# A change to a kernel

A Trainium2 kernel in raw Bass. Each change is traced through the code before it is run; then its result is given, and at the end why.

## The inputs

From the reference program:

~~~python
kernel_name = 'mk_xattn_ffn_d2_seqx_r4_1d6c0f'
~~~

The reference program's inputs, by name, type and shape:

~~~text
x: float32 [16, 128, 256]
ctx_1024: float32 [16, 128, 256]
fside_Bx16xSxS2_0: float32 [16, 16, 128, 128]
fside_SxS2_0: float32 [128, 128]
mask_BxS2_bf0: bool [16, 128]
mask_SxS2_bk0: bool [128, 128]
L0_xattn_Wq: float32 [256, 256]
L0_xattn_bq: float32 [256]
L0_xattn_Wk: float32 [256, 256]
L0_xattn_bk: float32 [256]
L0_xattn_Wv: float32 [256, 256]
L0_xattn_bv: float32 [256]
L0_xattn_Wo: float32 [256, 256]
L0_xattn_bo: float32 [256]
L0_ffn_gate_w: float32 [14, 256]
L0_ffn_w1: float32 [14, 256, 512]
L0_ffn_b1: float32 [14, 512]
L0_ffn_w2: float32 [14, 512, 256]
L0_ffn_b2: float32 [14, 256]
L1_xattn_Wq: float32 [256, 256]
L1_xattn_Wk: float32 [256, 256]
L1_xattn_Wv: float32 [256, 256]
L1_xattn_Wo: float32 [256, 256]
L1_ffn_Wfc_s: float32 [256, 1024]
L1_ffn_bfc_s: float32 [1024]
L1_ffn_Wproj_s: float32 [1024, 256]
L1_ffn_bproj_s: float32 [256]
L1_ffn_Wr: float32 [256, 8]
L1_ffn_Wfc: float32 [8, 256, 1024]
L1_ffn_bfc: float32 [8, 1024]
L1_ffn_Wproj: float32 [8, 1024, 256]
L1_ffn_bproj: float32 [8, 256]
~~~

## The kernel

This version passes the check below. Parts that the changes do not touch are left out, as marked.

~~~python
from contextlib import ExitStack
import concourse.bass as bass
from concourse import mybir
F32 = mybir.dt.float32
I32 = mybir.dt.int32
U32 = mybir.dt.uint32
U8 = mybir.dt.uint8
ALU = mybir.AluOpType
ACT = mybir.ActivationFunctionType
AX = mybir.AxisListType
P = 128
B = 16
D = 256
# ... lines 14 to 36 left out
def build(nc, a, out):
    with ExitStack() as top:
        top.enter_context(nc.allow_non_contiguous_dma(reason="small tables of the router"))
        names, phase_sems = [0], []
        def sem(name):
            names[0] += 1
            phase_sems.append(nc.alloc_semaphore(f"{name}_{names[0]}"))
            return phase_sems[-1]
# ... lines 45 to 60 left out
        c["before"] = sb("before", [P, P])
# ... lines 62 to 75 left out
        with ExitStack() as keep:
# ... lines 77 to 88 left out
            routing = table(alloc(keep), moe0)
            with ExitStack() as held:
# ... lines 91 to 94 left out
                route_and_project(nc, sem, alloc, a, c, moe0, routing, weights)
                end_phase()
                experts(nc, sem, alloc, c, moe0, routing, weights)
                end_phase()
            shared = shared_weights(nc, alloc(top, "right"), moe1)
            attention1(nc, sem, alloc, a, c, routing, shared, moe1)
            end_phase()
        routing = table(alloc(top), moe1)
        weights = expert_w2(nc, alloc(top), moe1)
        expert_w1(alloc(top), moe1, weights)
        shared_expert(nc, sem, alloc, c, moe1, routing, weights, shared, out)
        end_phase()
        experts(nc, sem, alloc, c, moe1, routing, weights, out)
        end_phase()
def attention0(nc, sem, alloc, a, c, weights, moe):
    E = moe.E
    with ExitStack() as stack:
# ... lines 112 to 145 left out
        bank = [stack.enter_context(nc.psum_tensor(f"attn0_bank{i}", [P, 512], F32)) for i in range(8)]
        S, TE, O, IN, Y = bank[0:4], bank[4], bank[5], bank[6], bank[7]
# ... lines 148 to 159 left out
        in_done, xcT_ready = sem("in_done"), sem("xcT_ready")
        q_done, k_done, v_done = sem("q_done"), sem("k_done"), sem("v_done")
# ... lines 162 to 180 left out
        def has(t):
            return 0 <= t < B
# ... lines 183 to 187 left out
        def _(sp):
# ... lines 189 to 224 left out
            for b in range(2, B):
                sp.wait_ge(in_done, b - 1)
# ... lines 227 to 242 left out
        def _(pool):
            def root(g):
# ... lines 245 to 248 left out
                pool.tensor_tensor(c["nmr"][:, some], nmean[:, some], c["rstd"][:, some], ALU.mult).then_inc(root_step, 1)
            def normed(b):
                pool.wait_ge(root_step, 2 * group_of(b) + 2)
                if b >= 2:
                    pool.wait_ge(in_done, b - 1)
                pool.tensor_scalar(xn[b % 2][:], c["X"][:, b], c["rstd"][:, b:b + 1], c["nmr"][:, b:b + 1],
                                   ALU.mult, ALU.add).then_inc(xn_ready, 1)
            def add_bo(b):
# ... lines 257 to 259 left out
                pool.tensor_tensor(c["X"][:, b], c["X"][:, b], c["bo"][:], ALU.add).then_inc(xb_ready, 1)
            def bias(b, half):
# ... lines 262 to 264 left out
                pool.tensor_tensor(fs[b % 2][:, heads], fs[b % 2][:, heads], bcast(amb[:, b:b + 1], [P, 8, P]),
                                   ALU.add).then_inc(bias_ready[half], 1)
            def layer_norm(b):
                pool.wait_ge(mv_ready, b + 1)
                pool.tensor_scalar(ve[:], mv[b % 2][:, 1:2], EPS, None, ALU.add).then_inc(ve_ready, 1)
# ... lines 270 to 272 left out
                pool.tensor_scalar(nm[:], mv[b % 2][:, 0:1], rs[:], -1.0, ALU.mult, ALU.mult).then_inc(nm_ready, 1)
                pool.wait_ge(nm_ready, b + 1)
                pool.tensor_scalar(c["Hn"][:, b], c["X"][:, b], rs[:], nm[:], ALU.mult, ALU.add).then_inc(h_ready, 1)
# ... lines 276 to 315 left out
        def _(pe):
# ... lines 317 to 340 left out
            def bring(b):
# ... lines 342 to 348 left out
                for i in range(DC):
                    pe.transpose(IN[:, i * P:(i + 1) * P], xn[par][:, i * P:(i + 1) * P], c["ident"][:])
                for i in range(DC):
                    last = pe.transpose(IN[:, (DC + i) * P:(DC + i + 1) * P], ctx_sb[par][:, i * P:(i + 1) * P],
                                        c["ident"][:])
                last.then_inc(in_done, 1)
            def project_q(b):
# ... lines 356 to 358 left out
                for co in range(DC):
                    for ci in range(DC):
                        last = pe.matmul(IN[:, co * P:(co + 1) * P], wq[:, ci, co * P:(co + 1) * P], xcT[b % 2][:, ci],
                                         start=(ci == 0), stop=(ci == DC - 1))
                last.then_inc(q_done, 1)
# ... lines 364 to 450 left out
            def logits(b):
# ... lines 452 to 456 left out
                for i in range(DC):
                    last = pe.matmul(IN[:, 0:E], hT[:, i], wr[:, i], start=(i == 0), stop=(i == DC - 1))
# ... lines 459 to 510 left out
        def _(act):
# ... lines 512 to 520 left out
            def w_out(m):
                act.wait_ge(w_turned, m + 1)
                act.activation(c["WT"][:, m].rearrange("p c o -> p (c o)"), w_bank[m][:], ACT.Copy).then_inc(w_ready, 1)
            def in_out(b):
                act.wait_ge(in_done, b + 1)
                if b >= 2:
                    act.wait_ge(v_done, b - 1)
                act.activation(xcT[b % 2][:].rearrange("p c t -> p (c t)"), IN[:], ACT.Copy).then_inc(xcT_ready, 1)
            def q_out(b):
                act.wait_ge(q_done, b + 1)
# ... lines 531 to 534 left out
                for ch in range(DC):
                    last = act.activation(qT[b % 2][:, ch], IN[:, ch * P:(ch + 1) * P], ACT.Identity,
# ... lines 537 to 545 left out
            def et_out(b, g):
# ... lines 547 to 549 left out
                act.activation(ET[:, HG * g:HG * g + HG].rearrange("p h t -> p (h t)"), TE[:], ACT.Copy
                               ).then_inc(eT_ready[g], 1)
            def h_out(b):
# ... lines 553 to 555 left out
                act.activation(hT[:].rearrange("p c t -> p (c t)"), HT[:, 0:D], ACT.Copy).then_inc(hT_ready, 1)
            w_out(0)
            w_out(1)
            for b in range(-1, B + 3):
# ... lines 560 to 564 left out
                if has(b + 1):
                    in_out(b + 1)
# ... lines 567 to 583 left out
        def _(dve):
            def ln_scales(g):
# ... lines 586 to 595 left out
                dve.tensor_scalar(nmean[:, first:end], c["MV"][:, first:end, 0], -1.0, None, ALU.mult)
                dve.tensor_scalar(c["nmr"][:, first:end], c["MV"][:, first:end, 1], EPS, None, ALU.add).then_inc(var_ready, 1)
            def mask(g):
                first, end = LN_GROUPS[g]
                some = slice(first, end)
                dve.tensor_scalar(amb[:, some], padu[:, some], -BIG, 10.0, ALU.mult, ALU.mult).then_inc(amh_ready, 1)
                dve.wait_ge(amh_ready, g + 2)
                dve.tensor_tensor(amb[:, some], amb[:, some], bcast(amh[:].rearrange("p (o s) -> p o s", o=1), [P, end - first, P]),
                                  ALU.add).then_inc(amb_ready, 1)
            def tables():
                dve.wait_ge(made, 3)
                dve.tensor_reduce(c["side"][:], c["hmask"][:].rearrange("p (r j) -> p j r", j=2), AX.X, ALU.add
# ... lines 608 to 610 left out
                dve.tensor_scalar(c["bqs"][:], table0[:, 0:DC], 0.5 * HD ** -0.5, None, ALU.mult).then_inc(tables_ready, 1)
                dve.tensor_copy(c["gT0"][:].rearrange("p c e -> p (c e)"), table0[:, 64:64 + DC * 14]).then_inc(tables_ready, 1)
            def second_mask():
# ... lines 614 to 616 left out
                dve.tensor_scalar(c["M1"][:], m1f[:], 1.0e9, -1.0e9, ALU.mult, ALU.add)
# ... lines 618 to 621 left out
            def k_out(b):
# ... lines 623 to 627 left out
                for ch in range(DC):
                    last = dve.scalar_tensor_tensor(
# ... lines 630 to 632 left out
                        bcast(c["side"][:].rearrange("p (j o) -> p j o", o=1), [P, 2, P]), ALU.add, ALU.mult)
                last.then_inc(k_ready, 1)
            def v_out(b):
# ... lines 636 to 641 left out
                dve.tensor_tensor(vaug[b % 2][:, :, 0:HD], Y[:, 0:D].rearrange("p (h d) -> p h d", d=HD),
                                  c["bv"][:].rearrange("p (h d) -> p h d", d=HD), ALU.add).then_inc(v_ready, 1)
            def minima(b, g):
# ... lines 645 to 648 left out
                for h in range(HG * g, HG * g + HG):
                    last = dve.tensor_tensor_reduce(U[:, h], scores_of(h), fs[b % 2][:, h],
                                                    -twice, BIG, ALU.add, ALU.min, mn[b % 2][:, h:h + 1])
# ... lines 652 to 663 left out
            def divide(b):
# ... lines 665 to 670 left out
                dve.tensor_tensor(on[:].rearrange("p (h d) -> p h d", d=HD), ob[:, :, 0:HD],
                                  bcast(rz[:].rearrange("p (h o) -> p h o", o=1), [P, H, HD]), ALU.mult
# ... lines 673 to 678 left out
            def residual(b):
                dve.wait_ge(wo_done, b + 1)
                dve.wait_ge(xb_ready, b + 1)
                dve.tensor_tensor(c["X"][:, b], c["X"][:, b], Y[:, 0:D], ALU.add).then_inc(x_ready, 1)
# ... lines 683 to 689 left out
            def logits_out(b):
                dve.wait_ge(lg_done, b + 1)
                dve.tensor_copy(LG[:, b], IN[:, 0:E]).then_inc(lg_ready, 1)
# ... lines 693 to 696 left out
            dve.tensor_scalar(amh[:], amh[:], 0.5, None, ALU.mult).then_inc(amh_ready, 1)
# ... lines 698 to 702 left out
                    o_out(b - 1)
                if has(b - 2):
                    stats(b - 2)
                if has(b + 1):
                    k_out(b + 1)
                if 0 <= b < len(LN_GROUPS) - 2:
                    ln_scales(b + 2)
                if b + 3 in [first for first, end in LN_GROUPS[2:]]:
                    mask(group_of(b + 3))
                if has(b - 1):
                    divide(b - 1)
                if has(b - 3):
                    logits_out(b - 3)
                if b >= 0 and has(b + 1):
                    v_out(b + 1)
                if has(b + 1):
                    minima(b + 1, 0)
                if has(b - 1):
                    turned(b - 1)
                if has(b + 1):
                    minima(b + 1, 1)
                if has(b):
                    et_out(b)
                if has(b + 1):
                    minima(b + 1, 2)
                    minima(b + 1, 3)
                if b == -1:
                    mask(1)
                    v_out(0)
                if b == B:
                    second_mask()
                if b == B + 1:
                    vec1_out()
def attention1(nc, sem, alloc, a, c, routing, shared, moe):
    E = moe.E
    with ExitStack() as stack:
        sb = alloc(stack)
        two, groups = range(2), range(NG)
        y = [sb(f"y{i}", [P, TOPK, D]) for i in range(4)]
        xn = [sb(f"xn{i}", [P, D]) for i in two]
        xT = [sb(f"xT{i}", [P, DC, P]) for i in two]
        qT = [sb(f"qT{i}", [P, DC, P]) for i in two]
        kside = [sb(f"kside{i}", [P, DC, 2, P]) for i in two]
        v_sb = [sb(f"v{i}", [P, D]) for i in two]
        vaug = [sb(f"vaug{i}", [P, H, VW]) for i in two]
        U = sb("U", [P, H, P])
        E_ = sb("E", [P, H, P])
        ET = sb("ET", [P, H, P])
        mn = [sb(f"mn{i}", [P, H]) for i in two]
        oT = sb("oT", [P, NG, P])
        rz = sb("rz", [P, H])
        on = sb("on", [P, D])
        onT = sb("onT", [P, DC, P])
        warm = sb("warm", [P, 1])
        st, sta = sb("st", [P, 6]), sb("sta", [P, 6])
        mv, mva = ([sb(f"{name}{i}", [P, 2]) for i in two] for name in ("mv", "mva"))
        ve, vea = sb("ve", [P, 1]), sb("vea", [P, 1])
        rs, rsa = sb("rs", [P, 1]), sb("rsa", [P, 1])
        nm, nma = sb("nm", [P, 1]), sb("nma", [P, 1])
        hT = sb("hT", [P, DC, P])
        bank = [stack.enter_context(nc.psum_tensor(f"attn1_bank{i}", [P, 512], F32)) for i in range(8)]
        S, TE, O, IN, Y = bank[0:4], bank[4], bank[5], bank[6], bank[7]
        wq, wo = c["WT"][:, 4], c["WT"][:, 7]
        scale = HD ** -0.5
        LG, wr = c["LG1"], c["gT1"]
# ... lines 768 to 774 stand in the diff
        s_done = sem("s_done")
        mn_ready, e_ready, et_done, eT_ready, o_done = (
            [sem(f"{name}{g}") for g in groups] for name in ("mn_ready", "e_ready", "et_done", "eT_ready", "o_done"))
        oT_ready, ob_done = sem("oT_ready"), sem("ob_done")
        rz_ready, on_ready = sem("rz_ready"), sem("on_ready")
        onT_done, onT_ready, wo_done = sem("onT_done"), sem("onT_ready"), sem("wo_done")
        x_ready, st_ready, mv_ready = sem("x_ready"), sem("st_ready"), sem("mv_ready")
        ve_ready, rs_ready, nm_ready, h_ready = sem("ve_ready"), sem("rs_ready"), sem("nm_ready"), sem("h_ready")
        hT_done, hT_ready = sem("hT_done"), sem("hT_ready")
        lg_done, lg_ready = sem("lg_done"), sem("lg_ready")
        block = stack.enter_context(nc.Block(no_gpsimd_drain=True))
        def has(t):
            return 0 <= t < B
        def scores_of(h):
            return S[(h % 8) // 2][:, (2 * (h // 8) + h % 2) * P:(2 * (h // 8) + h % 2 + 1) * P]
        @block.sync
        def _(sp):
            def fetch(b):
                if b >= 4:
                    sp.wait_ge(xadd_ready, b - 3)
                sp.dma_start(y[b % 4][:], token_outputs(c["yg"], b)).then_inc(y_got[b % 4], 16)
            def store_h(b):
                sp.wait_ge(h_ready, b + 1)
                sp.dma_start(token_rows(c["hn"], b), c["Hn"][:, b]).then_inc(c["hn_stored"][1], 16)
            for b in range(4):
                fetch(b)
            sp.wait_ge(kzero_ready, 2)
            for i in two:
                sp.wait_ge(c["kv_stored"][i], 16 * (B // 2))
            for b in range(B):
                par = b % 2
                if b >= 2:
                    sp.wait_ge(s_done, b - 1)
                for m in range(8):
                    rows = slice(HD * m, HD * m + HD)
                    sp.dma_start(kside[par][rows, :, m % 2], c["kv"][b, rows, 0:D].rearrange("p (c s) -> p c s", c=DC)
                                 ).then_inc(k_loaded[par], 16)
                if b >= 2:
                    sp.wait_ge(v_ready, b - 1)
                sp.dma_start(v_sb[par][:], c["kv"][b, :, D:2 * D]).then_inc(v_loaded[par], 16)
                if has(b + 4):
                    fetch(b + 4)
                if has(b - 5):
                    store_h(b - 5)
                if b == 3:
                    load_shared(sp, a, shared)
            for b in range(B - 5, B):
                store_h(b)
        @block.gpsimd
        def _(pool):
            def normed(b):
                pool.wait_ge(mva_ready, b + 1)
                pool.tensor_scalar(vea[:], mva[b % 2][:, 1:2], EPS, None, ALU.add).then_inc(vea_ready, 1)
                pool.wait_ge(vea_ready, b + 1)
                pool.tensor_tensor(rsa[:], vea[:], c["mhalf"][:, 0:1], ALU.pow).then_inc(rsa_ready, 1)
                pool.wait_ge(rsa_ready, b + 1)
                pool.tensor_scalar(nma[:], mva[b % 2][:, 0:1], rsa[:], -1.0, ALU.mult, ALU.mult).then_inc(nma_ready, 1)
                pool.wait_ge(nma_ready, b + 1)
                if b >= 2:
                    pool.wait_ge(in_done, b - 1)
                pool.tensor_scalar(xn[b % 2][:], c["X"][:, b], rsa[:], nma[:], ALU.mult, ALU.add).then_inc(xn_ready, 1)
            def layer_norm(b):
                pool.wait_ge(mv_ready, b + 1)
                pool.tensor_scalar(ve[:], mv[b % 2][:, 1:2], EPS, None, ALU.add).then_inc(ve_ready, 1)
                pool.wait_ge(ve_ready, b + 1)
                pool.tensor_tensor(rs[:], ve[:], c["mhalf"][:, 0:1], ALU.pow).then_inc(rs_ready, 1)
                pool.wait_ge(rs_ready, b + 1)
                pool.tensor_scalar(nm[:], mv[b % 2][:, 0:1], rs[:], -1.0, ALU.mult, ALU.mult).then_inc(nm_ready, 1)
# ... lines 843 to 849 stand in the diff
                pool.tensor_tensor(c["X"][:, b], c["X"][:, b], y1, ALU.add).then_inc(xadd_ready, 1)
            def v_in(b):
                pool.wait_ge(v_loaded[b % 2], 16 * (b // 2) + 16)
                if b >= 2:
                    pool.wait_ge(o_done[3], b - 1)
                else:
                    pool.wait_ge(vones_ready, 2)
                pool.tensor_copy(vaug[b % 2][:, :, 0:HD], v_sb[b % 2][:].rearrange("p (h d) -> p h d", d=HD)
                                 ).then_inc(v_ready, 1)
            for i in two:
                pool.memset(kside[i][:], 0.0).then_inc(kzero_ready, 1)
            for i in two:
                pool.memset(vaug[i][:], 1.0).then_inc(vones_ready, 1)
            for b in range(-3, B + 1):
                if has(b + 2):
                    normed(b + 2)
                if has(b + 3):
                    add_moe(b + 3)
                if has(b - 1):
                    layer_norm(b - 1)
                if has(b + 1):
                    v_in(b + 1)
        @block.tensor
        def _(pe):
            def bring(b):
                pe.wait_ge(xn_ready, b + 1)
                if b >= 4:
                    pe.wait_ge(hT_ready, b - 3)
                elif b >= 1:
                    pe.wait_ge(q_ready, b)
                for i in range(DC):
                    last = pe.transpose(IN[:, i * P:(i + 1) * P], xn[b % 2][:, i * P:(i + 1) * P], c["ident"][:])
                last.then_inc(in_done, 1)
            def project_q(b):
                pe.wait_ge(xT_ready, b + 1)
                for co in range(DC):
                    for ci in range(DC):
                        last = pe.matmul(IN[:, co * P:(co + 1) * P], wq[:, ci, co * P:(co + 1) * P], xT[b % 2][:, ci],
                                         start=(ci == 0), stop=(ci == DC - 1))
                last.then_inc(q_done, 1)
            def scores(b):
                par = b % 2
                pe.wait_ge(q_ready, b + 1)
                pe.wait_ge(k_loaded[par], 16 * 8 * (b // 2 + 1))
                if b >= 1:
                    for g in groups:
                        pe.wait_ge(mn_ready[g], b)
                for ch in range(DC):
                    for r in range(4):
                        rows = slice(32 * r, 32 * r + 32)
                        last = pe.matmul(S[r][:, ch * 2 * P:(ch + 1) * 2 * P], qT[par][rows, ch],
                                         kside[par][rows, ch].rearrange("p j s -> p (j s)"), start=True, stop=True)
                last.then_inc(s_done, 1)
            def turn_e(b, g):
                pe.wait_ge(e_ready[g], b + 1)
                if g >= 1:
                    pe.wait_ge(eT_ready[g - 1], b + 1)
                elif b >= 1:
                    pe.wait_ge(eT_ready[3], b)
                for j in range(HG):
                    last = pe.transpose(TE[:, j * P:(j + 1) * P], E_[:, HG * g + j], c["ident"][:])
                last.then_inc(et_done[g], 1)
            def outputs(b, g):
                if g == 0:
                    pe.wait_ge(v_ready, b + 1)
# ... lines 915 to 921 left out
            def turn_back(b):
                pe.wait_ge(oT_ready, b + 1)
                for g in groups:
                    last = pe.transpose(O[:, g * P:(g + 1) * P], oT[:, g], c["ident"][:])
                last.then_inc(ob_done, 1)
            def turn_out(b):
                pe.wait_ge(on_ready, b + 1)
                if b >= 2:
                    pe.wait_ge(lg_ready, b - 1)
                elif b == 1:
                    pe.wait_ge(x_ready, b)
                for i in range(DC):
                    last = pe.transpose(Y[:, i * P:(i + 1) * P], on[:, i * P:(i + 1) * P], c["ident"][:])
                last.then_inc(onT_done, 1)
            def project_out(b):
                pe.wait_ge(onT_ready, b + 1)
                for ci in range(DC):
                    last = pe.matmul(Y[:, 0:D], onT[:, ci], wo[:, ci], start=(ci == 0), stop=(ci == DC - 1))
                last.then_inc(wo_done, 1)
            def turn_h(b):
                pe.wait_ge(h_ready, b + 1)
                if has(b + 3):
                    pe.wait_ge(q_ready, b + 4)
                else:
                    pe.wait_ge(hT_ready, b)
                for i in range(DC):
                    last = pe.transpose(IN[:, i * P:(i + 1) * P], c["Hn"][:, b, i * P:(i + 1) * P], c["ident"][:])
                last.then_inc(hT_done, 1)
            def logits(b):
                pe.wait_ge(hT_ready, b + 1)
                if has(b + 1):
                    pe.wait_ge(x_ready, b + 2)
                else:
                    pe.wait_ge(lg_ready, b)
                for i in range(DC):
                    last = pe.matmul(Y[:, 0:E], hT[:, i], wr[:, i], start=(i == 0), stop=(i == DC - 1))
                last.then_inc(lg_done, 1)
            for b in range(-1, B + 3):
                if has(b):
                    scores(b)
                if has(b - 2):
                    turn_out(b - 2)
                if has(b - 3):
                    turn_h(b - 3)
                if has(b - 1):
                    turn_e(b - 1, 2)
                if has(b - 2):
                    project_out(b - 2)
                if has(b - 1):
                    turn_e(b - 1, 3)
                if has(b + 1):
                    bring(b + 1)
                if has(b - 1):
                    for g in groups:
                        outputs(b - 1, g)
                if has(b):
                    turn_e(b, 0)
                if has(b - 3):
                    logits(b - 3)
                if has(b + 1):
                    project_q(b + 1)
                if has(b):
                    turn_e(b, 1)
                if has(b - 1):
                    turn_back(b - 1)
# ... lines 987 to 997 stand in the diff
                    act.wait_ge(s_done, b - 1)
                act.activation(qT[b % 2][:].rearrange("p c t -> p (c t)"), IN[:, 0:D], ACT.Copy, scale=scale
                               ).then_inc(q_ready, 1)
            def exps(b, g):
                act.wait_ge(mn_ready[g], b + 1)
                if b >= 1:
                    act.wait_ge(et_done[g], b)
                for h in range(HG * g, HG * g + HG):
                    last = act.activation(E_[:, h], U[:, h], ACT.Exp, bias=mn[b % 2][:, h:h + 1], scale=-1.0)
                last.then_inc(e_ready[g], 1)
            def et_out(b, g):
                act.wait_ge(et_done[g], b + 1)
                if b >= 1:
                    act.wait_ge(o_done[g], b)
                act.activation(ET[:, HG * g:HG * g + HG].rearrange("p h t -> p (h t)"), TE[:], ACT.Copy
                               ).then_inc(eT_ready[g], 1)
            def turned(b):
                act.wait_ge(onT_done, b + 1)
                if b >= 1:
                    act.wait_ge(wo_done, b)
                act.activation(onT[:].rearrange("p c t -> p (c t)"), Y[:, 0:D], ACT.Copy).then_inc(onT_ready, 1)
            def h_out(b):
                act.wait_ge(hT_done, b + 1)
                if b >= 1:
                    act.wait_ge(lg_done, b)
                act.activation(hT[:].rearrange("p c t -> p (c t)"), IN[:, 0:D], ACT.Copy).then_inc(hT_ready, 1)
            for b in range(-1, B + 3):
                if has(b - 1):
                    et_out(b - 1, 0)
                    exps(b - 1, 2)
                if has(b):
                    q_out(b)
                if has(b - 1):
                    et_out(b - 1, 1)
                    exps(b - 1, 3)
                if has(b - 2):
                    turned(b - 2)
                if has(b - 3):
                    h_out(b - 3)
                if has(b - 1):
                    et_out(b - 1, 2)
# ... lines 1039 to 1056 stand in the diff
                dve.wait_ge(sta_ready, b + 1)
                if b >= 2:
                    dve.wait_ge(xn_ready, b - 1)
                dve.bn_aggr(mva[b % 2][:], sta[:]).then_inc(mva_ready, 1)
            def minima(b, g):
                dve.wait_ge(s_done, b + 1)
                if b >= 1:
                    dve.wait_ge(e_ready[g], b)
                for h in range(HG * g, HG * g + HG):
                    last = dve.tensor_tensor_reduce(U[:, h], scores_of(h), c["M1"][:],
                                                    -1.0, BIG, ALU.add, ALU.min, mn[b % 2][:, h:h + 1])
                last.then_inc(mn_ready[g], 1)
            def et_out(b):
                g = NG - 1
                dve.wait_ge(et_done[g], b + 1)
                if b >= 1:
                    dve.wait_ge(o_done[g], b)
                dve.tensor_copy(ET[:, HG * g:HG * g + HG].rearrange("p h t -> p (h t)"), TE[:]).then_inc(eT_ready[g], 1)
            def o_out(b):
                dve.wait_ge(o_done[3], b + 1)
                if b >= 1:
                    dve.wait_ge(ob_done, b)
                dve.tensor_copy(oT[:].rearrange("p g t -> p (g t)"), O[:]).then_inc(oT_ready, 1)
            def divide(b):
                dve.wait_ge(ob_done, b + 1)
                ob = O[:].rearrange("p (h w) -> p h w", w=VW)
                dve.reciprocal(rz[:], ob[:, :, HD]).then_inc(rz_ready, 1)
                dve.wait_ge(rz_ready, b + 1)
                if b >= 1:
                    dve.wait_ge(onT_done, b)
                dve.tensor_tensor(on[:].rearrange("p (h d) -> p h d", d=HD), ob[:, :, 0:HD],
                                  bcast(rz[:].rearrange("p (h o) -> p h o", o=1), [P, H, HD]), ALU.mult
                                  ).then_inc(on_ready, 1)
            def residual(b):
                dve.wait_ge(wo_done, b + 1)
                dve.scalar_tensor_tensor(c["X"][:, b], Y[:, 0:D], c["rowany"][:, 0:1], c["X"][:, b], ALU.mult, ALU.add
                                         ).then_inc(x_ready, 1)
            def stats(b):
                dve.wait_ge(x_ready, b + 1)
                dve.bn_stats(st[:], c["X"][:, b]).then_inc(st_ready, 1)
                dve.wait_ge(st_ready, b + 1)
                if b >= 2:
                    dve.wait_ge(h_ready, b - 1)
                dve.bn_aggr(mv[b % 2][:], st[:]).then_inc(mv_ready, 1)
            def logits_out(b):
                dve.wait_ge(lg_done, b + 1)
                dve.tensor_copy(LG[:, b], Y[:, 0:E]).then_inc(lg_ready, 1)
            for b in range(-3, B + 3):
                if has(b - 1):
                    o_out(b - 1)
                if has(b - 3):
                    logits_out(b - 3)
                if has(b):
                    minima(b, 3)
                if has(b + 3):
                    combine(b + 3)
                if has(b - 1):
                    divide(b - 1)
                if has(b + 2):
                    stats_ahead(b + 2)
                if has(b + 1):
                    minima(b + 1, 0)
# ... lines 1119 to 1124 stand in the diff
                    stats(b - 1)
                if has(b + 1):
                    minima(b + 1, 2)
def at(b):
    return slice(b, b + 1) if isinstance(b, int) else bass.ds(b, 1)
def after(b, n):
    return not isinstance(b, int) or b >= n
def upto(b, n):
    return not isinstance(b, int) or b <= n
def paired(eng, n, step, first=2):
    turns = (n - first - 2) // 2
    for i in range(first):
        step(i, i % 2, i // 2)
    with eng.Fori(0, turns) as i:
        step(i * 2 + first, 0, i + first // 2)
        step(i * 2 + first + 1, 1, i + first // 2)
    for i in range(first + 2 * turns, n):
        step(i, i % 2, i // 2)
def table(keep, moe):
    return {
        "w12": keep("w12", [P, B, TOPK]),
        "src": keep("src", [P, moe.slots], I32),
        "dst": keep("dst", [P, moe.slots], I32),
        "expert": keep("expert", [P, moe.slots], I32),
        "share": keep("share", [P, moe.slots]),
    }
def shared_weights(nc, keep, moe):
    return {
        "w1": keep("w1_shared", [P, DC, moe.F]),
        "w2": keep("w2_shared", [P, moe.FC, D]),
        "bias": keep("bias_shared", [P, D]),
        "loaded": nc.alloc_semaphore("shared_loaded"),
    }
def load_shared(sp, a, shared):
    sp.dma_start(shared["w1"][:], a["L1_ffn_Wfc_s"].rearrange("(c p) f -> p c f", p=P)).then_inc(shared["loaded"], 16)
    sp.dma_start(shared["w2"][:], a["L1_ffn_Wproj_s"].rearrange("(c p) d -> p c d", p=P)).then_inc(shared["loaded"], 16)
    sp.dma_start(shared["bias"][:], bcast(a["L1_ffn_bproj_s"].rearrange("(o d) -> o d", o=1), [P, D])
                 ).then_inc(shared["loaded"], 16)
def expert_w2(nc, keep, moe):
    return {
        "w2": keep("w2", [P, moe.E * moe.FC * D]),
        "b2": keep("b2", [P, moe.E * D]),
        "rows": keep("rows", [P, 2, D]),
        "rows_loaded": [nc.alloc_semaphore(f"rows_loaded{moe.layer}_{i}") for i in range(2)],
        "loaded": nc.alloc_semaphore(f"weights_loaded{moe.layer}"),
        "b2_loaded": nc.alloc_semaphore(f"b2_loaded{moe.layer}"),
    }
def expert_w1(keep, moe, weights):
    weights["w1"] = keep("w1", [P, moe.E * DC * moe.F])
def load_w2(sp, moe, weights, e):
    sp.dma_start(weights["w2"][:, bass.ds(e * (moe.FC * D), moe.FC * D)].rearrange("p (c d) -> p c d", d=D),
                 moe.w2[e].rearrange("(c p) d -> p c d", p=P)).then_inc(weights["loaded"], 16)
def load_w1(sp, moe, weights, e):
    sp.dma_start(weights["w1"][:, e * DC * moe.F:(e + 1) * DC * moe.F].rearrange("p (c f) -> p c f", c=DC),
                 moe.w1[e].rearrange("(c p) f -> p c f", p=P)).then_inc(weights["loaded"], 16)
def load_b2(sp, moe, weights):
    sp.dma_start(weights["b2"][:], bcast(moe.b2.rearrange("e d -> (e d)").rearrange("(o n) -> o n", o=1),
                                         [P, moe.E * D])).then_inc(weights["b2_loaded"], 16)
def route_buffers(sb, moe, weights):
    E, S = moe.E, moe.slots
    spare = weights["rows"][:].rearrange("p i d -> p (i d)") if S * (E - 1) <= 2 * D else sb("cmp", [P, S * (E - 1)])[:]
    r = {
        "cmp": spare[:, 0:S * (E - 1)].rearrange("p (s e) -> p s e", s=S),
        "top8": sb("top8", [P, B, 8]), "ix8": sb("ix8", [P, B, 8], U32), "ixf": sb("ixf", [P, B, TOPK]),
        "hot": [sb(f"hot{j}", [P, B, E]) for j in range(TOPK)], "both": sb("both", [P, B, E]),
# ... lines 1190 to 1201 left out
def route_counters(pool, r, iotas_ready):
    E, S = r["iota_e"].shape[1], r["iota_s"].shape[1]
# ... lines 1204 to 1218 left out
def route_slots(dve, c, moe, routing, r, R, step, iotas_ready, diff_ready, e2_ready, both_ready, ranks_done, start_ready):
    E, S, BE = moe.E, moe.slots, B * moe.E
    two = range(TOPK)
    LG, w12, full = c[f"LG{moe.layer}"], routing["w12"], [P, B, E]
# ... lines 1223 to 1245 left out
    dve.tensor_tensor(both[:], hot[0][:], hot[1][:], ALU.add).then_inc(both_ready, 1)
    dve.wait_ge(e2_ready, 1)
    link(dve.tensor_scalar(den[:], e2[:], 1.0, None, ALU.add))
    link(dve.reciprocal(w12[:, :, 0], den[:]))
    dve.tensor_tensor(w12[:, :, 1], w12[:, :, 0], e2[:], ALU.mult)
# ... lines 1251 to 1255 left out
    for d in (1, 2, 4, 8):
        dve.tensor_copy(to[:, 1:d + 1], src[:, 1:d + 1])
        link(dve.tensor_tensor(to[:, d + 1:], src[:, d + 1:], src[:, 1:B + 1 - d], ALU.add))
# ... lines 1259 to 1261 left out
    link(dve.tensor_reduce(nslot[:], over[:], AX.X, ALU.add))
    link(dve.tensor_copy(first[:, 1:E], nslot[:, 0:E - 1]))
    begin, spare, d = first, base, 1
    while d < E - 1:
        dve.tensor_copy(spare[:, 0:d + 1], begin[:, 0:d + 1])
        link(dve.tensor_tensor(spare[:, d + 1:E], begin[:, d + 1:E], begin[:, 1:E - d], ALU.add))
        begin, spare, d = spare, begin, 2 * d
    link(dve.tensor_scalar(spare[:], begin[:], float(P), None, ALU.mult))
    link(dve.tensor_tensor(pos[:].rearrange("p b e -> p (b e)"), R[:, 0:BE],
                           pre[:, 0:B].rearrange("p b e -> p (b e)"), ALU.add))
    link(dve.tensor_tensor(pos[:], pos[:], bcast(spare[:].rearrange("p (o e) -> p o e", o=1), full), ALU.add))
    for j in two:
        link(dve.tensor_tensor(tmp[:], pos[:], hot[j][:], ALU.mult))
        link(dve.tensor_reduce(rowf[:, j], tmp[:], AX.X, ALU.add))
    link(dve.tensor_scalar(r["start"][:], rowf[:], 1.0 / P, 0.5 / P - 0.5, ALU.mult, ALU.add))
    link(dve.tensor_scalar(r["start"][:], r["start"][:], ROUND, ROUND, ALU.add, ALU.subtract))
    link(dve.tensor_scalar(r["start"][:], r["start"][:], float(P), None, ALU.mult))
# ... lines 1279 to 1281 left out
    link(dve.tensor_reduce(expf[:], cmp, AX.X, ALU.add))
    dve.tensor_copy(routing["expert"][:], expf[:])
# ... lines 1284 to 1296 left out
def mark_slots(dve, r, n, slot_ready, w12=None):
    j, b = place_chunks(r)[n]
    to = r["in_slot"][n % len(r["in_slot"])]
    S = r["first_row"].shape[1]
    for i in range(to.shape[1]):
        last = dve.tensor_scalar(to[:, i, 0:S], r["first_row"][:], r["start"][:, j, b + i:b + i + 1],
                                  r["code"][:, j, b + i:b + i + 1], ALU.is_equal, ALU.mult)
        if w12 is not None:
            last = dve.tensor_scalar(to[:, i, S:2 * S], r["first_row"][:], r["start"][:, j, b + i:b + i + 1],
                                     w12[:, b + i, j:j + 1], ALU.is_equal, ALU.mult)
# ... lines 1307 to 1315 left out
def slot_rows(dve, routing, r, T, inverted, made, summed=False):
    dve.wait_ge(inverted, len(place_chunks(r)))
    dve.tensor_scalar(r["row"][:], T, 1.0, 0.0, ALU.subtract, ALU.max)
    dve.tensor_scalar(r["late"][:], T, B * P + 0.5, float(B * P), ALU.is_gt, ALU.mult)
# ... lines 1320 to 1322 left out
    dve.tensor_tensor(r["pad"][:], r["pad"][:], r["pad_row"][:], ALU.mult).then_inc(made, 1)
    dve.wait_ge(made, 2)
    dve.tensor_tensor(r["pad"][:], r["pad"][:], r["late" if summed else "row"][:], ALU.add).then_inc(made, 1)
    dve.tensor_copy(routing["src"][:], r["late"][:])
    dve.wait_ge(made, 3)
    dve.tensor_copy(routing["dst"][:], r["pad"][:]).then_inc(made, 1)
def gather_rows(pool, c, routing, weights, n):
    pool.indirect_dma_start(out=weights["rows"][:, n % 2], out_offset=None, in_=c["hn"], in_offset=bass.IndirectOffsetOnAxis(
        ap=routing["src"][:, n:n + 1].bitcast(U32), axis=0)).then_inc(weights["rows_loaded"][n % 2], 16)
def gather_first(pool, c, routing, moe, weights, made):
    pool.wait_ge(made, 4)
    pool.wait_ge(c["hn_stored"][moe.layer], 16 * B)
    for n in range(2):
        gather_rows(pool, c, routing, weights, n)
def route_and_project(nc, sem, alloc, a, c, moe, routing, weights):
    with ExitStack() as stack:
# ... lines 1339 to 1346 left out
        bank = [stack.enter_context(nc.psum_tensor(f"route{moe.layer}_bank{i}", [P, 512], F32)) for i in range(5)]
# ... lines 1348 to 1373 left out
        def _(act):
            def ctx_out(b):
# ... lines 1376 to 1378 left out
                act.activation(ctxT[b % 2][:].rearrange("p c t -> p (c t)"), C[b % 2][:, 0:D], ACT.Copy
                               ).then_inc(ctxT_ready, 1)
            def kv_out(b):
# ... lines 1382 to 1384 left out
                act.activation(kv_sb[b % 2][:], KV[b % 2][:], ACT.Copy).then_inc(kv_ready, 1)
# ... lines 1386 to 1426 left out
        def _(pool):
            route_counters(pool, r, iotas_ready)
            gather_first(pool, c, routing, moe, weights, made)
        @block.vector
        def _(dve):
            route_slots(dve, c, moe, routing, r, R, step, iotas_ready, diff_ready, e2_ready, both_ready, ranks_done,
# ... lines 1433 to 1436 left out
            slot_rows(dve, routing, r, T, inverted, made)
def shared_expert(nc, sem, alloc, c, moe, routing, weights, shared, out):
    FC, N, S = moe.FC, B, moe.slots
    w1, w2 = shared["w1"], shared["w2"]
    with ExitStack() as stack:
        sb = alloc(stack)
        two = range(2)
        xT = [sb(f"xT{i}", [P, DC, P]) for i in two]
# ... lines 1445 to 1451 left out
        bank = [stack.enter_context(nc.psum_tensor(f"shared_bank{i}", [P, 512], F32)) for i in range(8)]
        T, R, HB, Y = bank[0], bank[1], bank[2:6], bank[6:8]
# ... lines 1454 to 1458 left out
        xT_done, xT_ready = sem("xT_done"), sem("xT_ready")
# ... lines 1460 to 1472 left out
        def _(pool):
            route_counters(pool, r, iotas_ready)
            pool.wait_ge(shared["loaded"], 16 * 3)
            for b in range(B):
                pool.tensor_tensor(c["X"][:, b], c["X"][:, b], shared["bias"][:], ALU.add).then_inc(bias_added, 1)
            gather_first(pool, c, routing, moe, weights, made)
        @block.tensor
        def _(pe):
            def turn(n):
                if n >= 1:
                    pe.wait_ge(xT_ready, n)
# ... lines 1484 to 1486 left out
            def up(n):
                pe.wait_ge(xT_ready, n + 1)
                for f in range(FC):
                    if FC * n + f >= 4:
                        pe.wait_ge(hid_ready, FC * n + f - 3)
                    for i in range(DC):
                        last = pe.matmul(HB[f % 4][:, 0:P], w1[:, i, f * P:(f + 1) * P], xT[n % 2][:, i],
# ... lines 1494 to 1518 left out
        def _(act):
            def in_out(n):
                act.wait_ge(xT_done, n + 1)
                if n >= 2:
                    act.wait_ge(hid_done, FC * (n - 1))
                act.activation(xT[n % 2][:].rearrange("p c t -> p (c t)"), T[:, 0:D], ACT.Copy).then_inc(xT_ready, 1)
# ... lines 1525 to 1531 left out
            in_out(0)
            in_out(1)
# ... lines 1534 to 1537 left out
            for n in range(1, N):
                tile(n)
                if n + 1 < N:
                    in_out(n + 1)
        @block.vector
        def _(dve):
            def add_shared(n):
                dve.wait_ge(y_done, n + 1)
                dve.wait_ge(bias_added, n + 1)
                dve.tensor_tensor(c["X"][:, n], c["X"][:, n], Y[n % 2][:, 0:D], ALU.add).then_inc(y_added, 1)
            route_slots(dve, c, moe, routing, r, R, step, iotas_ready, diff_ready, e2_ready, both_ready, ranks_done,
                        start_ready)
            for n in range(N):
                if 2 <= n < 10:
                    for i in range(4 * (n - 2), 4 * (n - 1)):
                        mark_places(dve, r, i, start_ready, place_ready, inverted)
                        mark_slots(dve, r, i, slot_ready, routing["w12"])
                if n == 10:
                    slot_rows(dve, routing, r, slots_of[:, 0:S], inverted, made, summed=True)
                    dve.tensor_copy(routing["share"][:], slots_of[:, S:2 * S])
                add_shared(n)
def experts(nc, sem, alloc, c, moe, routing, weights, out=None):
# ... lines 1560 to 1562 left out
    with ExitStack() as stack:
# ... lines 1564 to 1567 left out
        xT = [sb(f"xT{i}", [P, DC, P]) for i in two]
# ... lines 1569 to 1574 left out
        bank = [stack.enter_context(nc.psum_tensor(f"experts{moe.layer}_bank{i}", [P, 512], F32)) for i in range(8)]
        T, HB, Y = bank[0:2], bank[2:6], bank[6:8]
        wp_ready = sem("wp_ready")
        xT_done = sem("xT_done")
        xT_ready = sem("xT_ready")
# ... lines 1580 to 1590 left out
        def _(pool):
            def gather(n):
                pool.wait_ge(xT_done, n - 1)
                gather_rows(pool, c, routing, weights, n)
            def scatter(n):
                pool.wait_ge(y_ready, n + 1)
                at_rows = bass.IndirectOffsetOnAxis(ap=routing["dst"][:, n:n + 1].bitcast(U32), axis=0)
# ... lines 1598 to 1603 left out
            def get_sums(n):
# ... lines 1605 to 1608 left out
                pool.indirect_dma_start(out=sums[n % 2], out_offset=None, in_=token_sums, in_offset=bass.IndirectOffsetOnAxis(
                    ap=routing["dst"][:, n:n + 1].bitcast(U32), axis=0), bounds_check=last_row, oob_is_err=False
# ... lines 1611 to 1624 left out
        def _(pe):
            def turn(n, par, k):
                pe.wait_ge(rows_loaded[par], 16 * k + 16)
                if after(n, 2):
                    pe.wait_ge(xT_ready, n - 1)
# ... lines 1630 to 1632 left out
            def expert_of(n):
                return pe.value_load(routing["expert"][0:1, at(n)], min_val=0, max_val=E - 1)
            def up(n, par, k):
                pe.wait_ge(xT_ready, n + 1)
                for f in range(FC):
# ... lines 1638 to 1642 left out
                    for i in range(DC):
                        last = pe.matmul(HB[f % 4][:, 0:P], piece[:, i, (f % CF) * P:(f % CF + 1) * P], xT[par][:, i],
# ... lines 1645 to 1668 left out
        def _(act):
            act.activation(warm[:], c["mhalf"][:, 0:1], moe.act)
            def slot(n, par, k):
                e = act.value_load(routing["expert"][0:1, at(n)], min_val=0, max_val=E - 1)
# ... lines 1673 to 1683 left out
        def _(dve):
            def in_out(n, par):
                dve.wait_ge(xT_done, n + 1)
                if after(n, 2):
                    dve.wait_ge(hid_done, FC * (n - 1))
                dve.tensor_copy(xT[par][:].rearrange("p c t -> p (c t)"), T[par][:, 0:D]).then_inc(xT_ready, 1)
            def bring_w1(n, par):
                e = dve.value_load(routing["expert"][0:1, at(n)], min_val=0, max_val=E - 1)
# ... lines 1692 to 1697 left out
            def slot(n, par, k):
                if upto(n, n_slots - 3):
                    bring_w1(n + 2, par)
                if upto(n, n_slots - 3):
                    in_out(n + 2, par)
                e = dve.value_load(routing["expert"][0:1, at(n)], min_val=0, max_val=E - 1)
                b2 = weights["b2"][:, bass.ds(e * D, D)]
                if out is None:
# ... lines 1706 to 1708 left out
                    dve.tensor_tensor(yb[par][:], Y[par][:, 0:D], b2, ALU.add).then_inc(y_ready, 1)
                else:
                    share = routing["share"][:, at(n)]
# ... lines 1712 to 1714 left out
                    dve.tensor_tensor(yb[par][:], Y[par][:, 0:D], b2, ALU.add).then_inc(biased, 1)
                    dve.wait_ge(biased, n + 1)
                    dve.wait_ge(sums_got[par], 16 * k + 16)
                    dve.scalar_tensor_tensor(yb[par][:], yb[par][:], share, sums[par], ALU.mult, ALU.add
                                             ).then_inc(y_ready, 1)
            in_out(0, 0)
            in_out(1, 1)
# ... lines 1722 to 1745 left out
~~~

## The check

Each version is built for the chip and then run in the instruction-level simulator with its race detector on. The run must end, and the outputs must be finite and agree with the reference within bounds. A version can fail by a data race, a semaphore race, a deadlock, NaN or inf, wrong values, a read of memory that it has not written, or a refusal by the build. The simulator fills memory that was never written with NaN and refuses most reads of bytes that still belong to an earlier tile. The race detector takes semaphore waits and drains, with what follows from them, as order. Queue order serves between TensorE's matmuls and transposes, except in the row-tile case below; on another engine it does not order a compute instruction's write after an earlier compute instruction's read, whatever the distance. It also counts as data races, when nothing orders them, two engines on one PSUM bank and 32-partition quadrant, reads included; two matmuls from different row tiles of one tiling mode into one bank and quadrant; and two Pool instructions in which different Q7 cores both read or both write the same 16 partitions, the cores being counted from each operand's start partition. A wait on an engine's compute instruction covers its earlier compute instructions. Most reads of SBUF or PSUM bytes last written under another tensor's name are refused, padding included.

## Change 1, to the kernel above

~~~diff
--- before.py
+++ after.py
@@ -768,7 +768,7 @@
         k_loaded, v_loaded = [sem(f"k_loaded{i}") for i in two], [sem(f"v_loaded{i}") for i in two]
         kzero_ready, vones_ready, v_ready = sem("kzero_ready"), sem("vones_ready"), sem("v_ready")
         y_got = [sem(f"y_got{i}") for i in range(4)]
-        y1_ready, y12_ready, clip_ready, xadd_ready = sem("y1_ready"), sem("y12_ready"), sem("clip_ready"), sem("xadd_ready")
+        y1_ready, y2_ready, y12_ready, clip_ready, xadd_ready = sem("y1_ready"), sem("y2_ready"), sem("y12_ready"), sem("clip_ready"), sem("xadd_ready")
         sta_ready, mva_ready = sem("sta_ready"), sem("mva_ready")
         vea_ready, rsa_ready, nma_ready, xn_ready = sem("vea_ready"), sem("rsa_ready"), sem("nma_ready"), sem("xn_ready")
         in_done, xT_ready, q_done, q_ready = sem("in_done"), sem("xT_ready"), sem("q_done"), sem("q_ready")
@@ -843,7 +843,12 @@
                 pool.wait_ge(nm_ready, b + 1)
                 pool.tensor_scalar(c["Hn"][:, b], c["X"][:, b], rs[:], nm[:], ALU.mult, ALU.add).then_inc(h_ready, 1)
             def add_moe(b):
-                y1 = y[b % 4][:, 0]
+                y1, y2 = y[b % 4][:, 0], y[b % 4][:, 1]
+                pool.wait_ge(y_got[b % 4], 16 * (b // 4) + 16)
+                pool.tensor_scalar(y2, y2, routing["w12"][:, b, 1:2], None, ALU.mult).then_inc(y2_ready, 1)
+                pool.wait_ge(y1_ready, b + 1)
+                pool.wait_ge(y2_ready, b + 1)
+                pool.tensor_tensor(y1, y1, y2, ALU.add).then_inc(y12_ready, 1)
                 pool.wait_ge(y12_ready, b + 1)
                 pool.tensor_scalar(y1, y1, 100.0, -100.0, ALU.min, ALU.max).then_inc(clip_ready, 1)
                 pool.wait_ge(clip_ready, b + 1)
@@ -987,11 +992,6 @@
         @block.scalar
         def _(act):
             act.activation(warm[:], c["mhalf"][:, 0:1], ACT.Exp)
-            def in_out(b):
-                act.wait_ge(in_done, b + 1)
-                if b >= 2:
-                    act.wait_ge(q_done, b - 1)
-                act.activation(xT[b % 2][:].rearrange("p c t -> p (c t)"), IN[:, 0:D], ACT.Copy).then_inc(xT_ready, 1)
             def q_out(b):
                 act.wait_ge(q_done, b + 1)
                 if b >= 2:
@@ -1039,18 +1039,18 @@
                 if has(b):
                     exps(b, 0)
                     exps(b, 1)
-                if has(b + 1):
-                    in_out(b + 1)
         @block.vector
         def _(dve):
             def combine(b):
-                y1, y2 = y[b % 4][:, 0], y[b % 4][:, 1]
+                y1 = y[b % 4][:, 0]
                 dve.wait_ge(y_got[b % 4], 16 * (b // 4) + 16)
                 dve.scalar_tensor_tensor(y1, y1, routing["w12"][:, b, 0:1], c["Hn"][:, b], ALU.mult, ALU.add
                                          ).then_inc(y1_ready, 1)
-                dve.wait_ge(y1_ready, b + 1)
-                dve.scalar_tensor_tensor(y1, y2, routing["w12"][:, b, 1:2], y1, ALU.mult, ALU.add
-                                         ).then_inc(y12_ready, 1)
+            def in_out(b):
+                dve.wait_ge(in_done, b + 1)
+                if b >= 2:
+                    dve.wait_ge(q_done, b - 1)
+                dve.tensor_copy(xT[b % 2][:].rearrange("p c t -> p (c t)"), IN[:, 0:D]).then_inc(xT_ready, 1)
             def stats_ahead(b):
                 dve.wait_ge(xadd_ready, b + 1)
                 dve.bn_stats(sta[:], c["X"][:, b]).then_inc(sta_ready, 1)
@@ -1119,6 +1119,8 @@
                     minima(b + 1, 1)
                 if has(b - 1):
                     residual(b - 1)
+                if has(b + 1):
+                    in_out(b + 1)
                 if has(b):
                     et_out(b)
                 if has(b - 1):
~~~

### Trace

1. Hunks in order.
 - Hunk 1 adds the semaphore `y2_ready`.
 - Hunk 2 (Pool, `add_moe`): scales `y[b % 4][:, 1]` in place by `routing["w12"][:, b, 1:2]`, then adds it into `y[b % 4][:, 0]`. It waits on `y_got`, `y1_ready` and `y2_ready`, and now increments `y12_ready`.
 - Hunk 3 (ScalarE): deletes the definition of `in_out`, which read bank `IN` and wrote `xT[b % 2]`.
 - Hunk 4: deletes ScalarE's call `in_out(b + 1)` at the end of its loop body. In the vector block, `combine` loses its second instruction, and a new DVE `in_out` copies `IN[:, 0:D]` to `xT` and increments `xT_ready`.
 - Hunk 5: DVE calls `in_out(b + 1)` after `residual(b - 1)` and before `et_out(b)`.

2. Semaphore `y2_ready`. It is incremented once per `add_moe(b)` by Pool and waited at `b + 1` by Pool alone. Trips 0, 7 and 15 wait for 1, 8 and 16. The counts match.

3. Pool's new operands. `y2` is an SBUF slice of [P, D], the scalar is a [P, 1] slice of `w12`, and the add has two SBUF inputs; no PSUM operand appears, so the rule that GpSimd cannot touch PSUM is kept. `y2` is written by the DMA `y[b % 4][:] <- token_outputs(...)`, and the wait `pool.wait_ge(y_got[b % 4], 16 * (b // 4) + 16)` covers it: b = 0 waits 16 on slot 0, b = 5 waits 32 on slot 1, b = 15 waits 64 on slot 3. Each slot is fetched four times, giving 64 at the end.

4. Does the next fetch overwrite `y2` while Pool still uses it? `fetch(b)` waits `xadd_ready >= b - 3`. For b = 4 that is `xadd_ready >= 1`, the increment at the end of `add_moe(0)`, later than both the scaling and the add, each of which Pool waits on through `y2_ready` and `y12_ready`. DVE's read of `y1` and `Hn` in `combine(0)` comes before `y1_ready`, on which Pool waits. That closes the slot reuse.

5. `y1` between engines. DVE writes it and increments `y1_ready`; Pool does `pool.wait_ge(y1_ready, b + 1)` before `pool.tensor_tensor(y1, y1, y2, ALU.add)`. The following clip waits `y12_ready >= b + 1`, now Pool's own increment. DVE no longer waits on `y12_ready`, and no printed line besides Pool's does. The dataflow is the same sum.

6. The new DVE `in_out` as an access. `IN` is read after `in_done >= b + 1`, from `bring(b)`; the next PE write to `IN` in `project_q(b)` waits `xT_ready >= b + 1`. `xT[b % 2]` is reused at b = 2 after `q_done >= 1`, the end of `project_q(0)`. As a copy from PSUM to SBUF it is legal on VectorE. So the bytes are ordered; what remains is where the instruction stands in DVE's queue.

7. Who waits on `xT_ready`? `project_q(b)` does: `pe.wait_ge(xT_ready, b + 1)`. It increments `q_done`; ScalarE's `q_out(b)` waits `q_done >= b + 1` and increments `q_ready`; `scores(b)` waits `q_ready >= b + 1` and increments `s_done`; DVE's `minima(b, g)` waits `s_done >= b + 1`. So `in_out(b)` must stand before `minima(b, 0)` on DVE, because the engine's queue is in order. Does it?

8. DVE by hand.
 - b = -3: only `has(b + 3)` holds: `combine(0)`, incrementing `y1_ready` to 1.
 - b = -2: `combine(1)`, then `stats_ahead(0)`, which waits `xadd_ready >= 1`. Pool's trip b = -3 runs `add_moe(0)` and supplies it. `mva_ready` becomes 1.
 - b = -1: `combine(2)`; `stats_ahead(1)` waits `xadd_ready >= 2`, from Pool's trip b = -2, which runs `normed(0)` first (needs `mva_ready >= 1`, present) and then `add_moe(1)`. Then `has(b + 1)` is `has(0)`, true: `minima(0, 0)` does `dve.wait_ge(s_done, 1)`. After it come `minima(0, 1)`, no residual, and only then `in_out(0)`.

9. Can `s_done` reach 1 while DVE stands there? Its only increment is `last.then_inc(s_done, 1)` in `scores`. PE's trip b = -1 issues `bring(0)` (waits `xn_ready >= 1`, given by Pool's `normed(0)`), then `project_q(0)`, which waits `xT_ready >= 1`. The only increment of `xT_ready` in this phase is DVE's `in_out`, since hunks 3 and 4 removed ScalarE's. `scores(0)` comes in PE's trip b = 0, after `project_q(0)`, and needs `q_ready >= 1` besides.

10. The cycle is therefore: DVE `minima(0, 0)` waits for PE `scores(0)`; `scores(0)` is behind PE `project_q(0)`, which waits for DVE `in_out(0)`; `in_out(0)` is behind `minima(0, 0)`. Could an earlier DVE trip issue `in_out(0)`? At b = -2, `has(-1)` is false, and no call stands outside the loop in the printed vector block. In the earlier arrangement ScalarE made this copy on a different queue, which kept it free of DVE's order. ScalarE, too, stands at `q_out(0)` with `q_done` at 0.

11. Remaining places. Later trips have the same inversion: at b = 6, `minima(7, 0)` precedes `in_out(7)`. ScalarE's remaining functions do not name `in_out`, so no dangling name is left at build. `q_out` still has its `q_done` wait. Nothing in the new code before the stall reads unwritten bytes: `y2`, `w12` and `Hn` are written before the phase or by the waited fetch.

12. Does a race precede the stall? Pool's accesses in `add_moe(0)` to `add_moe(2)` are chained by steps 3 to 5, and `xn` is written after `nma_ready`. Both engines read `w12` only. None is found, so the cycle of step 10 is met first, on every schedule: a forecast of a hang in the first trip of attention1 that issues `minima`.

Verdict before the run: it deadlocks (chance of passing: 2 in 100).

### Result

The version deadlocked.

~~~text
DeadlockException: Deadlock detected!
simulate(): machine quiescent with 48 timeline(s) still parked — deadlock:
  core 0 I-6158: parked on SemWait { wait: SyncWait { sync_type: semaphore, id: 136, ant_name: Some("s_done_307"), wait_mode: sem_ge_imm, wait_value: Some(1), wait_reg: None }, receive_overhead_ns: 0 }
  core 0 I-6419: parked on SemWait { wait: SyncWait { sync_type: semaphore, id: 127, ant_name: Some("mva_ready_298"), wait_mode: sem_ge_imm, wait_value: Some(3), wait_reg: None }, receive_overhead_ns: 35 }
  core 0 I-6840: parked on SemWait { wait: SyncWait { sync_type: semaphore, id: 133, ant_name: Some("xT_ready_304"), wait_mode: sem_ge_imm, wait_value: Some(1), wait_reg: None }, receive_overhead_ns: 29 }
[cut]
~~~

## Trying a fix

Step 10 found this cycle. In the message, `s_done_307` waiting for 1 is DVE's `minima(0, 0)`, and `xT_ready_304` waiting for 1 is PE's `project_q(0)`. `mva_ready_298` waiting for 3 is Pool's `normed(2)`, held up behind DVE. The fault is hunk 5's call position.

~~~diff
--- before.py
+++ after.py
@@ -1111,4 +1111,6 @@
                 if has(b + 3):
                     combine(b + 3)
+                if has(b + 1):
+                    in_out(b + 1)
                 if has(b - 1):
                     divide(b - 1)
@@ -1120,6 +1122,4 @@
                 if has(b - 1):
                     residual(b - 1)
-                if has(b + 1):
-                    in_out(b + 1)
                 if has(b):
                     et_out(b)
~~~

Standing just before `minima(b + 1, 0)` would not suffice: `divide(b - 1)` waits for `turn_back(b - 1)`, which PE issues after `project_q(b + 1)`. Placed before `divide`, `in_out(b + 1)` needs only `bring(b + 1)`, which precedes the `outputs(b - 1, 3)` that `o_out(b - 1)` already awaited. `in_out(0)` needs `normed(0)`, fed by the previous DVE trip. Accesses to `IN` and `xT` keep their waits; a race hidden by the stall is the remaining risk. Chance of passing: 92 in 100.

The patched version passed the check.

The pass confirms that the new call position ends the cycle, and the check found no race or second fault behind it; the patched version was not run on a chip. The patch cures the fault and keeps the whole change. It gives up the copy's late place on DVE.

Two corrections. "is DVE's `minima(0, 0)`" is unproven: SP's `sp.wait_ge(s_done, b - 1)` also waits for 1 at b = 2, and I-6158, the lowest number, suggests it. "needs only `bring(b + 1)`" omits the `q_done` wait. That `outputs(b - 1, 3)` raises `o_done[3]` rests on lines 915 to 921, which are left out.

## Why change 1 failed

An engine whose queue is in order cannot issue a copy that stands behind a wait which that copy must feed. The Trainium skill's PSUM and TensorE pages call the VectorE queue strict FIFO, and its hang page names unsatisfiable semaphore waits as a cause, so a chip would hang too (not run). Before the change ScalarE made the copy on its own queue, at the end of trip b = -1, which kept the `minima` waits harmless.

The trace in hindsight. The forecast was right. Steps 7 to 10 decided it. Step 5 has one false remark, that DVE "no longer waits" on `y12_ready`: before the change `combine` waited on `y1_ready` and only incremented `y12_ready`. Nothing in the verdict rests on it. The deadlock by itself does not settle the race reasoning of steps 3 to 6; the patched version, which keeps the lines of those steps, passed the check.

To carry over. When an instruction moves to another engine's in-order queue, follow its semaphore to every wait it feeds, and check that none of the instructions ahead of it on the new queue waits for something that depends on it, and that its own waits depend on nothing behind it there.
